# Rebalancing the group-1 z gate, the expert weight splits and the scan start-up between GpSimd, VectorE and TensorE

A Trainium2 kernel in raw Bass, reviewed for correctness before it was run.

## The reference

~~~python
import numpy as np
import jax
import jax.numpy as jnp
def _softmax(x, axis=-1):
    return jax.nn.softmax(x, axis=axis)
def _gelu(x):
    return jax.nn.gelu(x, approximate=True)
def _silu(x):
    return jax.nn.silu(x)
def _sigmoid(x):
    return jax.nn.sigmoid(x)
def _layernorm(x, axis=-1, eps=1e-05):
    m = jnp.mean(x, axis=axis, keepdims=True)
    v = jnp.var(x, axis=axis, keepdims=True)
    return (x - m) / jnp.sqrt(v + eps)
def _scatter_add(tgt, idx, src, axis=0):
    return tgt.at[idx].add(src)
def _segment_sum(src, seg, n):
    return jax.ops.segment_sum(src, seg, n)
kernel_name = 'mk_xattn_ffn_d1_seqx_r8_41d876'
def setup_inputs(seed: int=0):
    np.random.seed(seed)
    _w = jnp.asarray
    def _rec_inputs():
        import jax
        import jax.numpy as jnp
        _rk = jax.random.key(seed)
        x = 4.136e-05 + 0.9999 * jax.random.normal(jax.random.fold_in(_rk, 1), (4, 256, 256), jnp.float32)
        _lenS = 256 - jax.random.randint(jax.random.fold_in(_rk, 7), (4,), 0, max(1, 256 // 4) + 1, jnp.int32)
        _lenS2 = 256 - jax.random.randint(jax.random.fold_in(_rk, 8), (4,), 0, max(1, 256 // 4) + 1, jnp.int32)
        _ctx_1024P = jax.random.normal(jax.random.fold_in(_rk, 11), (4, 16, 128), jnp.float32)
        _ctx_1024c = jax.random.dirichlet(jax.random.fold_in(_rk, 511), 0.3 * jnp.ones((16,), jnp.float32), (4, 256))
        _ctx_1024t = jnp.einsum('bsk,bkd->bsd', _ctx_1024c, _ctx_1024P)
        _ctx_1024t = _ctx_1024t * jax.lax.rsqrt(jnp.mean(jnp.square(_ctx_1024t)) + 1e-12) * 0.953939
        ctx_1024 = -0.000292821 + 1.00034 * (_ctx_1024t + 0.3 * jax.random.normal(jax.random.fold_in(_rk, 611), (4, 256, 128), jnp.float32))
        return (x, ctx_1024)
    x, ctx_1024 = _rec_inputs()
    def _L0_xattn_setup():
        import jax, jax.numpy as jnp
        import numpy as np
        import math
        B, L, DM = (2, 256, 128)
        DS, DC, EXP = (16, 4, 2)
        DI = EXP * DM
        DR = math.ceil(DM / 16)
        DT_MIN, DT_MAX, DT_FLOOR = (0.001, 0.1, 0.0001)
        def _ssm_forward(hidden_states, z, in_proj_w, conv_w, conv_b, x_proj_w, dt_proj_w, dt_proj_b, A_log, D):
            b = hidden_states.shape[0]
            x = jnp.einsum('ed,bld->bel', in_proj_w, hidden_states)
            xp = jnp.pad(x, ((0, 0), (0, 0), (DC - 1, 0)))
            xc = jax.lax.conv_general_dilated(xp, conv_w[:, None, :], window_strides=(1,), padding='VALID', dimension_numbers=('NCH', 'OIH', 'NCH'), feature_group_count=DI)
            u = jax.nn.silu(xc + conv_b[None, :, None])
            x_dbl = jnp.einsum('ke,bel->bkl', x_proj_w, u)
            dt_lo = x_dbl[:, :DR]
            Bm = x_dbl[:, DR:DR + DS]
            Cm = x_dbl[:, DR + DS:]
            delta = jax.nn.softplus(jnp.einsum('er,brl->bel', dt_proj_w, dt_lo) + dt_proj_b[None, :, None])
            A = -jnp.exp(A_log)
            def step(state, xs):
                d_t, B_t, C_t, u_t = xs
                dA = jnp.exp(d_t[..., None] * A)
                state = state * dA + (d_t * u_t)[..., None] * B_t[:, None, :]
                y_t = jnp.einsum('ben,bn->be', state, C_t)
                return (state, y_t)
            xs = (jnp.moveaxis(delta, -1, 0), jnp.moveaxis(Bm, -1, 0), jnp.moveaxis(Cm, -1, 0), jnp.moveaxis(u, -1, 0))
            state0 = jnp.zeros((b, DI, DS), delta.dtype)
            _, ys = jax.lax.scan(step, state0, xs)
            y = jnp.moveaxis(ys, 0, -1)
            y = y + D[None, :, None] * u
            y = y * jax.nn.silu(z)
            return jnp.swapaxes(y, 1, 2)
        key = jax.random.key(seed)
        ks = jax.random.split(key, 8)
        hidden_states = jax.random.normal(ks[0], (B, L, DM), jnp.float32)
        z = jax.random.normal(ks[1], (B, DI, L), jnp.float32)
        in_proj_w = jax.random.normal(ks[2], (DI, DM), jnp.float32) * DM ** (-0.5)
        conv_w = jax.random.normal(ks[3], (DI, DC), jnp.float32) * DC ** (-0.5)
        conv_b = jnp.zeros((DI,), jnp.float32)
        x_proj_w = jax.random.normal(ks[4], (DR + 2 * DS, DI), jnp.float32) * DI ** (-0.5)
        dt_std = DR ** (-0.5)
        dt_proj_w = jax.random.uniform(ks[5], (DI, DR), jnp.float32, -dt_std, dt_std)
        dt = jnp.exp(jax.random.uniform(ks[6], (DI,), jnp.float32) * (math.log(DT_MAX) - math.log(DT_MIN)) + math.log(DT_MIN))
        dt = jnp.clip(dt, DT_FLOOR)
        dt_proj_b = dt + jnp.log(-jnp.expm1(-dt))
        A_log = jnp.log(jnp.broadcast_to(jnp.arange(1, DS + 1, dtype=jnp.float32), (DI, DS)))
        D = jnp.ones((DI,), jnp.float32)
        return dict(hidden_states=hidden_states, z=z, in_proj_w=in_proj_w, conv_w=conv_w, conv_b=conv_b, x_proj_w=x_proj_w, dt_proj_w=dt_proj_w, dt_proj_b=dt_proj_b, A_log=A_log, D=D)
    _L0_xattn_all = _L0_xattn_setup()
    _L0_xattn_in = {k: v for k, v in _L0_xattn_all.items() if k in ('in_proj_w', 'conv_w', 'conv_b', 'x_proj_w', 'dt_proj_w', 'dt_proj_b', 'A_log', 'D')}
    del _L0_xattn_all
    def _L0_ffn_setup():
        import jax, jax.numpy as jnp
        import numpy as np
        E = 8
        TOPK = 2
        H = 256
        I = 512
        B, S = (2, 256)
        def _swiglu(x, gw, uw, dw):
            return jax.nn.silu(x @ gw) * (x @ uw) @ dw
        key = jax.random.key(seed)
        ks = jax.random.split(key, 8)
        s = 1.0 / np.sqrt(H)
        si = 1.0 / np.sqrt(I)
        return {'hidden_states': jax.random.normal(ks[0], (B, S, H), dtype=jnp.float32), 'wg': jax.random.normal(ks[1], (E, H), dtype=jnp.float32) * s, 'gate_w': jax.random.normal(ks[2], (E, H, I), dtype=jnp.float32) * s, 'up_w': jax.random.normal(ks[3], (E, H, I), dtype=jnp.float32) * s, 'down_w': jax.random.normal(ks[4], (E, I, H), dtype=jnp.float32) * si, 'shared_gate_w': jax.random.normal(ks[5], (H, I), dtype=jnp.float32) * s, 'shared_up_w': jax.random.normal(ks[6], (H, I), dtype=jnp.float32) * s, 'shared_down_w': jax.random.normal(ks[7], (I, H), dtype=jnp.float32) * si}
    _L0_ffn_all = _L0_ffn_setup()
    _L0_ffn_in = {k: v for k, v in _L0_ffn_all.items() if k in ('wg', 'gate_w', 'up_w', 'down_w', 'shared_gate_w', 'shared_up_w', 'shared_down_w')}
    del _L0_ffn_all
    return {'x': x, 'ctx_1024': ctx_1024, 'L0_xattn_in_proj_w': _L0_xattn_in['in_proj_w'], 'L0_xattn_conv_w': _L0_xattn_in['conv_w'], 'L0_xattn_conv_b': _L0_xattn_in['conv_b'], 'L0_xattn_x_proj_w': _L0_xattn_in['x_proj_w'], 'L0_xattn_dt_proj_w': _L0_xattn_in['dt_proj_w'], 'L0_xattn_dt_proj_b': _L0_xattn_in['dt_proj_b'], 'L0_xattn_A_log': _L0_xattn_in['A_log'], 'L0_xattn_D': _L0_xattn_in['D'], 'L0_ffn_wg': _L0_ffn_in['wg'], 'L0_ffn_gate_w': _L0_ffn_in['gate_w'], 'L0_ffn_up_w': _L0_ffn_in['up_w'], 'L0_ffn_down_w': _L0_ffn_in['down_w'], 'L0_ffn_shared_gate_w': _L0_ffn_in['shared_gate_w'], 'L0_ffn_shared_up_w': _L0_ffn_in['shared_up_w'], 'L0_ffn_shared_down_w': _L0_ffn_in['shared_down_w']}
def reference(x, ctx_1024, L0_xattn_in_proj_w, L0_xattn_conv_w, L0_xattn_conv_b, L0_xattn_x_proj_w, L0_xattn_dt_proj_w, L0_xattn_dt_proj_b, L0_xattn_A_log, L0_xattn_D, L0_ffn_wg, L0_ffn_gate_w, L0_ffn_up_w, L0_ffn_down_w, L0_ffn_shared_gate_w, L0_ffn_shared_up_w, L0_ffn_shared_down_w):
    import jax
    import jax.numpy as jnp
    def _L0_xattn_ref(hidden_states, z, in_proj_w, conv_w, conv_b, x_proj_w, dt_proj_w, dt_proj_b, A_log, D):
        import jax, jax.numpy as jnp
        import numpy as np
        import math
        B, L, DM = (2, 256, 128)
        DS, DC, EXP = (16, 4, 2)
        DI = EXP * DM
        DR = math.ceil(DM / 16)
        DT_MIN, DT_MAX, DT_FLOOR = (0.001, 0.1, 0.0001)
        def _ssm_forward(hidden_states, z, in_proj_w, conv_w, conv_b, x_proj_w, dt_proj_w, dt_proj_b, A_log, D):
            b = hidden_states.shape[0]
            x = jnp.einsum('ed,bld->bel', in_proj_w, hidden_states)
            xp = jnp.pad(x, ((0, 0), (0, 0), (DC - 1, 0)))
            xc = jax.lax.conv_general_dilated(xp, conv_w[:, None, :], window_strides=(1,), padding='VALID', dimension_numbers=('NCH', 'OIH', 'NCH'), feature_group_count=DI)
            u = jax.nn.silu(xc + conv_b[None, :, None])
            x_dbl = jnp.einsum('ke,bel->bkl', x_proj_w, u)
            dt_lo = x_dbl[:, :DR]
            Bm = x_dbl[:, DR:DR + DS]
            Cm = x_dbl[:, DR + DS:]
            delta = jax.nn.softplus(jnp.einsum('er,brl->bel', dt_proj_w, dt_lo) + dt_proj_b[None, :, None])
            A = -jnp.exp(A_log)
            def step(state, xs):
                d_t, B_t, C_t, u_t = xs
                dA = jnp.exp(d_t[..., None] * A)
                state = state * dA + (d_t * u_t)[..., None] * B_t[:, None, :]
                y_t = jnp.einsum('ben,bn->be', state, C_t)
                return (state, y_t)
            xs = (jnp.moveaxis(delta, -1, 0), jnp.moveaxis(Bm, -1, 0), jnp.moveaxis(Cm, -1, 0), jnp.moveaxis(u, -1, 0))
            state0 = jnp.zeros((b, DI, DS), delta.dtype)
            _, ys = jax.lax.scan(step, state0, xs)
            y = jnp.moveaxis(ys, 0, -1)
            y = y + D[None, :, None] * u
            y = y * jax.nn.silu(z)
            return jnp.swapaxes(y, 1, 2)
        return _ssm_forward(hidden_states, z, in_proj_w, conv_w, conv_b, x_proj_w, dt_proj_w, dt_proj_b, A_log, D)
    def _L0_ffn_ref(hidden_states, wg, gate_w, up_w, down_w, shared_gate_w, shared_up_w, shared_down_w):
        import jax, jax.numpy as jnp
        import numpy as np
        E = 8
        TOPK = 2
        H = 256
        I = 512
        B, S = (2, 256)
        def _swiglu(x, gw, uw, dw):
            return jax.nn.silu(x @ gw) * (x @ uw) @ dw
        b, s, h = hidden_states.shape
        x = hidden_states.reshape(-1, h)
        shared_out = _swiglu(x, shared_gate_w, shared_up_w, shared_down_w)
        logits = x.astype(jnp.float32) @ wg.T
        probs = jax.nn.softmax(logits, axis=-1)
        topw, sel = jax.lax.top_k(probs, TOPK)
        topw = topw / jnp.sum(topw, axis=-1, keepdims=True)
        topw = topw.astype(hidden_states.dtype)
        expert_w = jnp.sum(topw[..., None] * jax.nn.one_hot(sel, E, dtype=topw.dtype), axis=1)
        out = jnp.zeros_like(x)
        for e in range(E):
            y = _swiglu(x, gate_w[e], up_w[e], down_w[e])
            out = out + y * expert_w[:, e:e + 1]
        return (out + shared_out).reshape(b, s, h)
    x = x + _L0_xattn_ref(ctx_1024, _layernorm(x, axis=-1), L0_xattn_in_proj_w, L0_xattn_conv_w, L0_xattn_conv_b, L0_xattn_x_proj_w, L0_xattn_dt_proj_w, L0_xattn_dt_proj_b, L0_xattn_A_log, L0_xattn_D)
    x = x + _L0_ffn_ref(_layernorm(x, axis=-1), L0_ffn_wg, L0_ffn_gate_w, L0_ffn_up_w, L0_ffn_down_w, L0_ffn_shared_gate_w, L0_ffn_shared_up_w, L0_ffn_shared_down_w)
    return x
_drawn_inputs = setup_inputs
def setup_inputs(seed=0):
    import zlib
    import numpy as np
    out = dict(_drawn_inputs(seed))
    spreads = {'L0_xattn_conv_b': (0.0, 0.1), 'L0_xattn_D': (1.0, 0.2)}
    factors = {}
    for name, (base, spread) in spreads.items():
        noise = np.random.default_rng([zlib.crc32(name.encode()), seed]).standard_normal(out[name].shape)
        drawn = base * np.exp(spread * noise) if base else spread * noise
        out[name] = jnp.asarray(drawn.astype(out[name].dtype))
    for name, factor in factors.items():
        out[name] = (out[name] * factor).astype(out[name].dtype)
    return out
~~~

## The kernel before

This version passed the check below.

Parts that the change does not touch are left out, as marked.

~~~python
from contextlib import ExitStack
import concourse.bass as bass
from concourse import mybir
F32 = mybir.dt.float32
F32R = mybir.dt.float32r
BF16 = mybir.dt.bfloat16
I32 = mybir.dt.int32
ALU = mybir.AluOpType
ACT = mybir.ActivationFunctionType
AX_X = mybir.AxisListType.X
P = 128
B = 4
L = 256
TL = L // P
G = 2
GB = B // G
T = GB * L
TT = T // P
DM = 128
H = 256
KH = H // P
NS = 16
DR = 8
DC = 4
I = 512
E = 8
EPS = 1e-5
IC = I // P
X = E + 1
SLOTS = X * IC
UNITS = NS * KH
PAIR = 2 * IC
MATS = 3
MAT_COLS = KH * I
GATE, UP, DOWN = range(MATS)
SUMS_AHEAD = (2, 1)
BC = 2 * NS
PARTS = 3
XP = PARTS * BC + DR
SEED = 0x5F3759DF
CUTS = (2, 4, 6)
EARLY = NS // 4
PAIRS = E // 2
assert UNITS == (E // 2) * PAIR and (I // P) * H == MAT_COLS
C_INW = 0
C_TAPS = C_INW + H
C_IDENT = C_TAPS + DC * H
C_RANK = C_IDENT + P
C_SEL = C_RANK + E
C_CONVB = C_SEL + BC + 1
C_DTB = C_CONVB + KH
C_ALOG = C_DTB + KH
C_D = C_ALOG + KH * NS
C_XPW = C_D + KH
C_WG = C_XPW + KH * XP
C_END = C_WG + KH * E
def build(nc, x, ctx_t, params, dt_w, weights, out):
    with ExitStack() as stack:
        def sb(name, shape, dt=F32):
            return stack.enter_context(nc.sbuf_tensor(name, shape, dt))
        def ps(name, shape):
            return stack.enter_context(nc.psum_tensor(name, shape, F32))
        def sem(name):
            return stack.enter_context(nc.semaphore(name))
# ... lines 65 to 133 left out
        in_wk_done = sem("in_wk_done")
        w_in = [sem(f"w_in{m}") for m in range(MATS)]
        setup_pool, setup_exp, setup_dve = sem("setup_pool"), sem("setup_exp"), sem("setup_dve")
        conv_done = sem("conv_done")
        conv_taken = sem("conv_taken")
        u_done = sem("u_done")
        xdbl_done = sem("xdbl_done")
        dt_rows_done = sem("dt_rows_done")
        rows_hi_done = sem("rows_hi_done")
        rows_done = sem("rows_done")
        dtp_done = sem("dtp_done")
        abs_done = sem("abs_done")
        step_exp_done = sem("step_exp_done")
        step_w_done = sem("step_w_done")
        ln_done = sem("ln_done")
        step_rest_done = sem("step_rest_done")
        step_log_done = sem("step_log_done")
        delta_done = sem("delta_done")
        du_done = sem("du_done")
        z_done = sem("z_done")
        tanh_z_done = sem("tanh_z_done")
        gate2_done = sem("gate2_done")
        acc_ready = sem("acc_ready")
        yg_done = sem("yg_done")
        yt_done = sem("yt_done")
        x2_done = sem("x2_done")
        x2t_done = sem("x2t_done")
        x2_s_done = sem("x2_s_done")
        x2_hi_done = sem("x2_hi_done")
        x2_lo_done = sem("x2_lo_done")
        logits_done = sem("logits_done")
        shifted = sem("shifted")
        exp_done = sem("exp_done")
        out_stored = sem("out_stored")
        pre_link = sem("pre_link")
        post_link = sem("post_link")
        b_done = sem("b_done")
        c_done = sem("c_done")
        decay_done = sem("decay_done")
        drive_done = [sem(f"drive_done{k}") for k in range(KH)]
        b_taken = sem("b_taken")
        scan_done = sem("scan_done")
        part_done = sem("part_done")
        sum_done = [sem(f"sum_done{k}") for k in range(KH)]
# ... lines 178 to 188 left out
        def split_job(r, last):
            at = r % IC
            if at == IC - 1 and last < 1:
                return 2, GATE
            if at < 2 and last < 2:
                return 1, UP + at
            return None
        @block.sync
        def _(sp):
# ... lines 198 to 213 left out
            for first, end in ((1, X), (X, G * X)):
                with sp.Fori(first, end) as n:
                    for m in range(MATS):
                        sp.wait_ge(split_done, (n - 1) * MATS + m + 1)
                        load(n, n if first == 1 else n - X, m)
            for g in range(G):
# ... lines 220 to 224 left out
        def _(pe):
# ... lines 226 to 254 left out
            def spread(g, n, bank, first, done):
                nc.tensor.matmul(bank[:, :], sel[:, bass.ds(n + first, 1)].to_broadcast([PARTS * BC, P]),
                                 rows[g][:, :], start=True, stop=True).then_inc(done, 1)
            def spread_b(g, n):
                pe.wait_ge(drive_done[1], g * NS + n + 1)
                if g == 0:
                    pe.wait_ge(b_taken, n + 1)
                else:
                    pe.wait_ge(drive_done[0], g * NS + n + 1)
                spread(g, n, ps_b, 0, b_done)
            def spread_c(g, n):
                pe.wait_ge(part_done, g * UNITS + n * KH + 2)
                spread(g, n, ps_c, NS, c_done)
            def sum_init():
                pe.wait_ge(acc_ready, 1)
                nc.tensor.matmul(ps_sum[:, :], ident, u[0][:, 0, :], start=True, stop=True, skip_group_check=True)
            def sum_unit(n, odd):
                pe.wait_ge(part_done, n * KH + 3)
                nc.tensor.matmul(ps_sum[:, :], ident, part_odd[:, :] if odd else part[0][:, :], start=False,
                                 stop=True, skip_group_check=True).then_inc(sum_done[0], 1)
            def states_of_0(first, end):
                with pe.Fori(0, (end - first) // 2) as m:
                    for odd in (1, 0):
                        n = m * 2 + (first + 1 - odd)
                        spread_c(0, n)
                        spread_b(0, n + 1)
                        sum_unit(n - 1, 1 - odd)
            def spreads(g, first, end):
                with pe.Fori(first, end) as n:
                    spread_b(g, n)
                    spread_c(g, n)
            def transpose_y(g):
                pe.wait_ge(yg_done, g + 1)
# ... lines 288 to 293 left out
                mm.then_inc(yt_done, 1)
            def transpose_x2(g):
                pe.wait_ge(x2_done, g + 1)
                for k in range(KH):
                    for t in range(TT):
                        mm = nc.tensor.transpose(ps_post[g][k][:, t * P:(t + 1) * P], x2[:, t, k * P:(k + 1) * P], ident)
                mm.then_inc(x2t_done, 1)
            def logits(g):
                pe.wait_ge(x2_s_done, g + 1)
                for t in range(TT):
                    for k in range(KH):
                        mm = nc.tensor.matmul(ps_logits[g][:, t * E:(t + 1) * E], x2_s[:, k, t * P:(t + 1) * P],
                                              wg[:, k, :], start=(t == 0 and k == 0), stop=(k == KH - 1),
                                              skip_group_check=True)
                mm.then_inc(logits_done, 1)
            def gate_up(g, p, r):
                c, at, i = g * SLOTS + p * PAIR + r, r % IC, (r // IC + g) % 2
                if at == 0:
                    pe.wait_ge(split_done, expert(g, p, r) * MATS + UP + 1)
                pe.wait_ge(hid_done, c + 1)
                for bank, m in ((ps_gate[r % 2], GATE), (ps_up[r % 2], UP)):
                    todo = [(w, act, k) for w, act in ((w_hi, x2_hi), (w_hi, x2_lo), (w_lo, x2_hi)) for k in range(KH)]
                    for n, (w, act, k) in enumerate(todo):
                        col = k * I + at * P
                        mm = nc.tensor.matmul(bank[:, :], w[i][m][:, col:col + P], act[g][:, k, :],
                                              start=(n == 0), stop=(n == len(todo) - 1))
                mm.then_inc(gu_done, 1)
            def down(g, p, r):
                c, at, i = g * SLOTS + p * PAIR + r, r % IC, (r // IC + g) % 2
                if at == 0:
                    pe.wait_ge(split_done, expert(g, p, r) * MATS + DOWN + 1)
                    pe.wait_ge(y_taken, expert(g, p, r) + 1)
                pe.wait_ge(hid_lo_done, c + 3)
                for t in range(TT):
                    for n, (h, w) in enumerate(((hid_hi, w_hi), (hid_hi, w_lo), (hid_lo, w_hi))):
                        mm = nc.tensor.matmul(ps_y[t // 2][:, t % 2, :], h[r % 2][:, t * P:(t + 1) * P],
                                              w[i][DOWN][:, at * H:(at + 1) * H],
                                              start=(at == 0 and n == 0 and t % 2 == 0),
                                              stop=(at == IC - 1 and n == 2), skip_group_check=True)
                mm.then_inc(down_done, 1)
            def expert(g, p, r):
                return g * X + p * 2 + r // IC
            def pair(g, p, states):
                for r in range(PAIR):
                    ahead = states and r % KH == 1
                    n = EARLY + p * (PAIR // KH) + (r + 1) // KH
                    if ahead:
                        spread_b(1, n)
                    gate_up(g, p, r + 2)
                    if ahead:
                        spread_c(1, n)
                    down(g, p, r)
            pe.wait_ge(setup_pool, 1)
# ... lines 347 to 354 left out
            pe.wait_ge(setup_pool, 4)
            spreads(0, 0, 1)
            convolve(1, [1])
            spread_b(0, 1)
            sum_init()
            states_of_0(1, CUTS[0] + 1)
            x_proj(1)
            states_of_0(CUTS[0] + 1, CUTS[1] + 1)
            dt_proj(1)
            states_of_0(CUTS[1] + 1, NS - 1)
            spread_c(0, NS - 1)
            pe.wait_ge(rows_done, G)
            pe.wait_ge(b_taken, NS + 1)
            spread_b(1, 0)
            sum_unit(NS - 2, 0)
            sum_unit(NS - 1, 1)
            spread_c(1, 0)
            pe.wait_ge(abs_done, G * KH)
            spreads(1, 1, 2)
            transpose_y(0)
            spreads(1, 2, EARLY - 1)
            transpose_x2(0)
            spread_b(1, EARLY - 1)
            logits(0)
            spread_c(1, EARLY - 1)
            pe.wait_ge(x2_lo_done, 1)
            gate_up(0, 0, 0)
            spreads(1, EARLY, EARLY + 1)
            gate_up(0, 0, 1)
            for g in range(G):
                pair(g, 0, states=g == 0)
                with pe.Fori(1, PAIRS - 1) as p:
                    pair(g, p, states=g == 0)
                for r in range(PAIR):
                    gate_up(g, PAIRS - 1, r + 2)
                    down(g, PAIRS - 1, r)
                    if g == 0 and r == 0:
                        transpose_y(1)
                    if g == 0 and r == 5:
                        transpose_x2(1)
                    if g == 0 and r == 7:
                        logits(1)
                for r in range(IC):
                    if r < 2:
                        gate_up(g, PAIRS, r + 2)
                    elif g + 1 < G:
                        if r == 2:
                            pe.wait_ge(x2_lo_done, g + 2)
                        gate_up(g + 1, 0, r - 2)
                    down(g, PAIRS, r)
        @block.scalar
        def _(act):
            def take_conv(g):
                for k in range(KH):
                    act.wait_ge(conv_done, g * KH + k + 1)
                    if g > 0:
                        act.wait_ge(delta_done, (g - 1) * KH + k + 1)
                    bank = ps_y[k][:, :, :].rearrange("p t h -> p (t h)")
                    nc.scalar.activation(conv_h[:, k, :], bank, ACT.Identity, bias=convb[:, k:k + 1], scale=0.5)
                    nc.scalar.activation(tanh_u[:, k, :], bank, ACT.Tanh, bias=convb[:, k:k + 1],
                                         scale=0.5).then_inc(conv_taken, 1)
            def take_z(g):
                act.wait_ge(z_done, g + 1)
                nc.scalar.activation(tanh_z[:, :, :], z[:, :, :], ACT.Tanh, scale=0.5).then_inc(tanh_z_done, 1)
            def take_rows(g):
                act.wait_ge(xdbl_done, g + 1)
                nc.scalar.copy(dt_rows[:, :], ps_up[0][PARTS * BC:XP, :]).then_inc(dt_rows_done, 1)
                nc.scalar.copy(rows[g][:, :], ps_up[0][0:PARTS * BC, :]).then_inc(rows_hi_done, 1)
            def take_step(g):
# ... lines 424 to 452 left out
            def take_x2(g):
# ... lines 454 to 457 left out
                act.wait_ge(x2_s_done, g + 1)
                nc.scalar.copy(x2_hi[g][:, :, :], x2_s[:, :, :]).then_inc(x2_hi_done, 1)
            def router_exp(g):
                act.wait_ge(shifted, g + 1)
                nc.scalar.activation(prob[:, :, :], logit[:, :, :], ACT.Exp).then_inc(exp_done, 1)
            def split_hi(n, i, m):
                act.wait_ge(w_in[m], (n + 1) * 16)
                if not (isinstance(n, int) and n < 2):
                    if m == DOWN:
                        act.wait_ge(down_done, (n - 1) * IC + 2)
                    else:
                        act.wait_ge(gu_done, (n - 1) * IC)
                nc.scalar.copy(w_hi[i][m][:, :], w_raw[m][:, :]).then_inc(w_hi_done, 1)
            def gate_tanh(g, q, r):
                act.wait_ge(gu_done, g * SLOTS + q + 1)
# ... lines 473 to 513 left out
            for g in range(G):
# ... lines 515 to 519 left out
                for r in range(PAIR):
                    slot(g, PAIRS - 1, r, last=g * (r // IC))
                    if g == 0 and r == 6:
                        take_x2(1)
                for r in range(IC):
                    slot(g, PAIRS, r, last=2 * g)
                    if g == 0 and r == 0:
                        router_exp(1)
        @block.gpsimd
        def _(pool):
            nc.gpsimd.memset(ctx_sb[:, :, 0:DC - 1], 0.0).then_inc(setup_pool, 1)
            for i in range(2):
                nc.gpsimd.memset(decay[i][:, :, 0:1], 0.0).then_inc(setup_pool, 1)
            pool.wait_ge(par_in, 32)
            nc.gpsimd.tensor_copy(sel[:, :], par[0:PARTS * BC, C_SEL:C_CONVB]).then_inc(setup_pool, 1)
            for k in range(KH):
                pool.sem_inc(sum_done[k], SUMS_AHEAD[k])
                pool.sem_inc(drive_done[k], 1)
            pool.sem_inc(hid_lo_done, 2)
            def start_sum(g):
                pool.wait_ge(xdbl_done, g + 1)
                pool.wait_ge(du_done, (g + 1) * KH)
                nc.gpsimd.tensor_tensor(u[g][:, :, :], u[g][:, :, :], d_skip.unsqueeze(2).to_broadcast([P, KH, T]),
                                        ALU.mult).then_inc(acc_ready, 1)
                pool.wait_ge(acc_ready, g + 1)
            def first_drive(n):
                pool.wait_ge(b_taken, n + 2)
                pool.wait_ge(scan_done, n * KH + 1)
                nc.gpsimd.tensor_tensor(drive[0][:, :], du[0][:, 0, :], b_row[:, :], ALU.mult).then_inc(drive_done[0], 1)
            def add_unit(g, n, k):
                pool.wait_ge(part_done, g * UNITS + n * KH + k + 3)
                pool.wait_ge(sum_done[k], g * NS + n + SUMS_AHEAD[k])
                nc.gpsimd.tensor_tensor(u[g][:, k, :], u[g][:, k, :], part[k][:, :], ALU.add).then_inc(sum_done[k], 1)
            def states_of_0(first, end):
                with pool.Fori(first, end) as n:
                    first_drive(n + 1)
                    add_unit(0, n, 1)
            def sums(g, first, end):
                with pool.Fori(first, end) as n:
                    for k in range(KH):
                        add_unit(g, n, k)
            def split_lo(n, i, m):
                pool.wait_ge(w_hi_done, n * MATS + m + 1)
                nc.gpsimd.tensor_tensor(w_lo[i][m][:, :], w_raw[m][:, :], w_hi[i][m][:, :].bitcast(F32),
                                        ALU.subtract).then_inc(split_done, 1)
            def rest_hid(g, q, r):
                pool.wait_ge(hid_hi_done, g * SLOTS + q + 1)
                nc.gpsimd.tensor_tensor(hid_lo[r % 2][:, :], hid[r % 2][:, :], hid_hi[r % 2][:, :].bitcast(F32),
                                        ALU.subtract).then_inc(hid_lo_done, 1)
            def rest_x2(g):
                pool.wait_ge(x2_hi_done, g + 1)
                nc.gpsimd.tensor_tensor(x2_lo[g][:, :, :], x2_s[:, :, :], x2_hi[g][:, :, :].bitcast(F32),
                                        ALU.subtract).then_inc(x2_lo_done, 1)
            def slot(g, p, r, last=0, units=False):
                rest_hid(g, p * PAIR + r, r)
                if split_job(r, last):
                    ahead, m = split_job(r, last)
                    split_lo(g * X + p * 2 + r // IC + ahead, (r // IC + ahead + g) % 2, m)
                if units:
                    add_unit(1, EARLY + p * (PAIR // KH) + r // KH, r % KH)
            for m in range(MATS):
                split_lo(0, 0, m)
            start_sum(0)
            first_drive(0)
            states_of_0(0, CUTS[1])
            split_lo(1, 1, GATE)
            states_of_0(CUTS[1], NS - 1)
            start_sum(1)
            add_unit(0, NS - 1, 1)
            sums(1, 0, 2)
            rest_x2(0)
            sums(1, 2, EARLY)
            for g in range(G):
                for r in range(PAIR):
                    slot(g, 0, r, units=g == 0)
                with pool.Fori(1, PAIRS - 1) as p:
                    for r in range(PAIR):
                        slot(g, p, r, units=g == 0)
                for r in range(PAIR):
                    slot(g, PAIRS - 1, r, last=g * (r // IC))
                    if g == 0 and r == 6:
                        rest_x2(1)
                for r in range(IC):
                    slot(g, PAIRS, r, last=2 * g)
        @block.vector
        def _(dve):
            links = {}
            def link(ins, chain):
                links[chain.name] = links.get(chain.name, 0) + 1
                ins.then_inc(chain, 1)
                dve.wait_ge(chain, links[chain.name])
            def pre(ins):
                link(ins, pre_link)
            def post(ins):
                link(ins, post_link)
            def rsqrt(step):
                y = yi[:, :].bitcast(F32)
                step(nc.vector.tensor_scalar(ve[:, :], mv[:, :, 1], EPS, None, ALU.add))
                step(nc.vector.tensor_scalar(yi[:, :], ve[:, :].bitcast(I32), 1, None, ALU.logical_shift_right))
                step(nc.vector.tensor_scalar(yi[:, :], yi[:, :], -1.0, float(SEED), ALU.mult, ALU.add))
                for _ in range(3):
                    step(nc.vector.scalar_tensor_tensor(out=nr[:, :], in0=y, scalar=-0.5, in1=y, op0=ALU.mult,
                                                        op1=ALU.mult))
                    step(nc.vector.tensor_tensor(nr[:, :], nr[:, :], ve[:, :], ALU.mult))
                    step(nc.vector.scalar_tensor_tensor(out=y, in0=nr[:, :], scalar=1.5, in1=y, op0=ALU.add,
                                                        op1=ALU.mult))
            def moments(g, step):
                for t in range(TT):
# ... lines 628 to 632 left out
            def normed(g, dst):
                for t in range(TT):
                    ins = nc.vector.tensor_scalar(dst(t), x_sb[:, g * GB + t // TL, t % TL, :], mv[:, t, 0:1],
                                                  yi[:, t:t + 1].bitcast(F32), ALU.subtract, ALU.mult)
                return ins
            def pre_norm(g):
                if g > 0:
                    dve.wait_ge(gate2_done, g)
                normed(g, lambda t: z[:, t % TL, (t // TL) * L:(t // TL + 1) * L]).then_inc(z_done, 1)
            def pre_u(g):
                for k in range(KH):
                    dve.wait_ge(conv_taken, g * KH + k + 1)
                    nc.vector.scalar_tensor_tensor(out=u[g][:, k, :], in0=tanh_u[:, k, :], scalar=1.0,
                                                   in1=conv_h[:, k, :], op0=ALU.add, op1=ALU.mult).then_inc(u_done, 1)
            def pre_gate(g):
                dve.wait_ge(tanh_z_done, g + 1)
                nc.vector.scalar_tensor_tensor(out=gate2[g][:, :, :], in0=tanh_z[:, :, :], scalar=1.0,
                                               in1=z[:, :, :], op0=ALU.add, op1=ALU.mult).then_inc(gate2_done, 1)
            def pre_rows(g):
                a, b, c = (slice(n * BC, (n + 1) * BC) for n in range(PARTS))
# ... lines 653 to 658 left out
            def pre_step(g):
                halves = [(k, g * KH + k + 1) for k in range(KH)]
                for k, count in halves:
                    dve.wait_ge(step_exp_done, count)
                    nc.vector.tensor_scalar(step_w[:, k, :], step_e[:, k, :], 1.0, None, ALU.add).then_inc(step_w_done, 1)
                for k, count in halves:
                    dve.wait_ge(step_w_done, count)
                    nc.vector.scalar_tensor_tensor(out=step_e[:, k, :], in0=step_w[:, k, :], scalar=-1.0,
                                                   in1=step_e[:, k, :], op0=ALU.add,
                                                   op1=ALU.subtract).then_inc(step_rest_done, 1)
                for k, count in halves:
# ... lines 670 to 673 left out
                for k, count in halves:
                    dve.wait_ge(step_log_done, count)
                    nc.vector.scalar_tensor_tensor(out=delta[g][:, k, :], in0=step_v[:, k, :], scalar=0.0,
                                                   in1=step_e[:, k, :], op0=ALU.max, op1=ALU.add).then_inc(delta_done, 1)
                for k, count in halves:
                    dve.wait_ge(delta_done, count)
                    nc.vector.tensor_tensor(du[g][:, k, :], delta[g][:, k, :], u[g][:, k, :],
                                            ALU.mult).then_inc(du_done, 1)
            def unit_drive(g, n, k):
                if g == 0:
                    dve.wait_ge(b_taken, n + 2)
                else:
                    dve.wait_ge(b_done, NS + n + 1)
                dve.wait_ge(scan_done, g * UNITS + n * KH + k + 1)
                nc.vector.tensor_tensor(drive[k][:, :], du[g][:, k, :], ps_b[:, :], ALU.mult).then_inc(drive_done[k], 1)
            def unit_scan(g, n, k):
                v = g * UNITS + n * KH + k
                dve.wait_ge(drive_done[k], g * NS + n + 2)
                dve.wait_ge(decay_done, v + 1)
                dve.wait_ge(part_done, v + 1)
                nc.vector.tensor_tensor_scan(state[k][:, :], decay[k][:, :, :].rearrange("p b l -> p (b l)"),
                                             drive[k][:, :], 0.0, ALU.mult, ALU.add).then_inc(scan_done, 1)
            def unit_part(g, n, k, odd=0):
                dve.wait_ge(c_done, g * NS + n + 1)
                dve.wait_ge(scan_done, g * UNITS + n * KH + k + 3)
                dve.wait_ge(sum_done[k], g * NS + n + (1 if g == 0 else SUMS_AHEAD[k]))
                dst = part_odd if odd and k == 0 else part[k]
                nc.vector.tensor_tensor(dst[:, :], state[k][:, :], ps_c[:, :], ALU.mult).then_inc(part_done, 1)
            def units_of_0(first, end):
                dve.wait_ge(du_done, KH)
                with dve.Fori(0, (end - first) // 2) as m:
                    for odd in range(2):
                        n = m * 2 + (first + odd)
                        unit_drive(0, n, 1)
                        for k in range(KH):
                            unit_scan(0, n, k)
                        for k in range(KH):
                            unit_part(0, n, k, odd)
            def units_of_1(first, end):
                dve.wait_ge(du_done, G * KH)
                with dve.Fori(first, end) as n:
                    for step in (unit_drive, unit_scan, unit_part):
                        for k in range(KH):
                            step(1, n, k)
            def post_gate(g):
                for k in range(KH):
                    dve.wait_ge(sum_done[k], (g + 1) * NS + SUMS_AHEAD[k])
                    y = ps_sum[:, :] if (g, k) == (0, 0) else u[g][:, k, :]
                    ins = nc.vector.scalar_tensor_tensor(out=yg[:, k, :], in0=y, scalar=0.5, in1=gate2[g][:, k, :],
                                                         op0=ALU.mult, op1=ALU.mult)
                ins.then_inc(yg_done, 1)
            def post_add(g):
                dve.wait_ge(yt_done, g + 1)
                for b in range(GB):
                    xb = x_sb[:, g * GB + b].rearrange("p t h -> p (t h)")
                    ins = nc.vector.tensor_tensor(xb, xb, ps_post[g][b][:, :], ALU.add)
                post(ins)
            def post_norm(g):
                normed(g, lambda t: x2[:, t, :]).then_inc(x2_done, 1)
            def wide(ap):
                return ap.unsqueeze(2).to_broadcast([P, TT, E])
            ranks = rank.unsqueeze(1).to_broadcast([P, TT, E])
            top, total, first, second, mark, share = (small[:, n, :] for n in range(6))
            def route_exp(g):
                dve.wait_ge(logits_done, g + 1)
                lg = ps_logits[g][:, 0:TT * E].rearrange("p (t e) -> p t e", t=TT)
                post(nc.vector.tensor_reduce(top, lg, AX_X, ALU.max))
                nc.vector.tensor_tensor(logit[:, :, :], lg, wide(top), ALU.subtract).then_inc(shifted, 1)
            def route_first(g):
                dve.wait_ge(exp_done, g + 1)
                post(nc.vector.tensor_reduce(total, prob[:, :, :], AX_X, ALU.add))
                post(nc.vector.reciprocal(total, total))
                post(nc.vector.tensor_tensor(prob[:, :, :], prob[:, :, :], wide(total), ALU.mult))
                post(nc.vector.tensor_reduce(first, prob[:, :, :], AX_X, ALU.max))
                post(nc.vector.tensor_tensor(pick[:, :, :], prob[:, :, :], wide(first), ALU.is_equal))
                post(nc.vector.tensor_tensor(pick[:, :, :], pick[:, :, :], ranks, ALU.mult))
                post(nc.vector.tensor_reduce(mark, pick[:, :, :], AX_X, ALU.max))
                post(nc.vector.tensor_tensor(pick[:, :, :], ranks, wide(mark), ALU.is_equal))
            def route_second(g):
                post(nc.vector.scalar_tensor_tensor(out=rest[:, :, :], in0=pick[:, :, :], scalar=-2.0,
                                                    in1=prob[:, :, :], op0=ALU.mult, op1=ALU.add))
                post(nc.vector.tensor_reduce(second, rest[:, :, :], AX_X, ALU.max))
                post(nc.vector.tensor_tensor(pick2[:, :, :], rest[:, :, :], wide(second), ALU.is_equal))
                post(nc.vector.tensor_tensor(pick2[:, :, :], pick2[:, :, :], ranks, ALU.mult))
                post(nc.vector.tensor_reduce(mark, pick2[:, :, :], AX_X, ALU.max))
                post(nc.vector.tensor_tensor(pick2[:, :, :], ranks, wide(mark), ALU.is_equal))
            def route_weights(g):
                post(nc.vector.tensor_tensor(share, first, second, ALU.add))
                post(nc.vector.tensor_scalar(share, share, 2.0, None, ALU.mult))
                post(nc.vector.reciprocal(share, share))
                post(nc.vector.tensor_tensor(pick[:, :, :], pick[:, :, :], pick2[:, :, :], ALU.add))
                post(nc.vector.tensor_tensor(pick[:, :, :], pick[:, :, :], prob[:, :, :], ALU.mult))
                post(nc.vector.tensor_tensor(wts[g][:, :, :], pick[:, :, :], wide(share), ALU.mult))
            def gate_mul(g, q, r):
                dve.wait_ge(tanh_done, g * SLOTS + q + 1)
                dve.wait_ge(hid_done, g * SLOTS + q + 2)
                nc.vector.scalar_tensor_tensor(out=gated[:, :], in0=tanh_g[r % 2][:, :], scalar=1.0,
                                               in1=ps_gate[r % 2][:, :], op0=ALU.add, op1=ALU.mult).then_inc(gated_done, 1)
            def up_mul(g, q, r):
                dve.wait_ge(gated_done, g * SLOTS + q + 1)
                dve.wait_ge(hid_lo_done, g * SLOTS + q + 1)
                nc.vector.tensor_tensor(hid[r % 2][:, :], gated[:, :], ps_up[r % 2][:, :], ALU.mult).then_inc(hid_done, 1)
            def add_expert(g, e):
                dve.wait_ge(down_done, g * SLOTS + e * IC + IC + 2)
# ... lines 778 to 783 left out
            def slot(g, p, r, units=False):
# ... lines 785 to 789 left out
                if r % IC == 1:
                    if isinstance(p, int) and p == 0 and r == 1:
                        if g > 0:
                            add_expert(g - 1, E)
# ... lines 794 to 799 left out
            for k in range(KH):
                half = slice(k * P, (k + 1) * P)
                nc.vector.tensor_tensor(in_wk[:, :, half], taps[:, :, half],
                                        in_w[:, half].unsqueeze(1).to_broadcast([P, DC, P]),
                                        ALU.mult).then_inc(in_wk_done, 1)
            dve.wait_ge(par_in, 32)
            nc.vector.tensor_scalar(convb[:, :], par[:, C_CONVB:C_DTB], 0.5, None, ALU.mult).then_inc(setup_dve, 1)
            dve.wait_ge(setup_exp, 1)
            nc.vector.tensor_scalar(a_neg[:, :, :], a_neg[:, :, :], -1.0, None, ALU.mult).then_inc(setup_dve, 1)
            for s, n in ((hid_done, 2), (down_done, 2), (scan_done, 2), (part_done, 2), (y_taken, 1)):
                dve.sem_inc(s, n)
# ... lines 811 to 817 left out
            moments(1, pre)
            rsqrt(pre)
            pre_rows(0)
            pre_gate(0)
            pre_step(0)
            pre_norm(1)
            units_of_0(0, CUTS[0])
            pre_u(1)
            units_of_0(CUTS[0], CUTS[1])
            pre_rows(1)
            units_of_0(CUTS[1], CUTS[2])
            pre_step(1)
            units_of_0(CUTS[2], NS)
            units_of_1(0, 1)
            post_gate(0)
            units_of_1(1, 2)
            post_add(0)
            moments(0, post)
            rsqrt(post)
            post_norm(0)
            units_of_1(2, EARLY)
            pre_gate(1)
            route_exp(0)
            route_first(0)
            route_second(0)
            route_weights(0)
            for g in range(G):
                for r in range(PAIR):
                    slot(g, 0, r, units=g == 0)
                    if g == 1 and r == 0:
                        route_weights(1)
                with dve.Fori(1, PAIRS - 1) as p:
                    for r in range(PAIR):
                        slot(g, p, r, units=g == 0)
                for r in range(PAIR):
                    slot(g, PAIRS - 1, r)
                    if g == 0 and r == 0:
                        post_gate(1)
                    if g == 0 and r == 1:
                        post_add(1)
                    if g == 0 and r == 2:
                        moments(1, post)
                    if g == 0 and r == 3:
                        rsqrt(post)
                    if g == 0 and r == 4:
                        post_norm(1)
                for r in range(IC):
                    slot(g, PAIRS, r)
                    if g == 0 and r == 0:
                        route_exp(1)
                    if g == 0 and r == 2:
                        route_first(1)
                    if g == 0 and r == 3:
                        route_second(1)
            add_expert(G - 1, E)
def kernel(x, ctx_1024, L0_xattn_in_proj_w, L0_xattn_conv_w, L0_xattn_conv_b, L0_xattn_x_proj_w,
# ... lines 874 to 878 left out
    def halves(a):
        a = np.asarray(a).reshape(-1, P, int(np.prod(np.shape(a)[1:], dtype=int)))
        return a.transpose(1, 0, 2).reshape(P, -1)
    xp = np.asarray(L0_xattn_x_proj_w).T
    xp = np.concatenate([xp[:, DR:]] * PARTS + [xp[:, :DR]], axis=1)
    sel = np.zeros((P, BC + 1), np.float32)
    sel[:PARTS * BC, :BC] = np.tile(np.eye(BC, dtype=np.float32), (PARTS, 1))
    params = np.concatenate([
        np.asarray(L0_xattn_in_proj_w).T, np.tile(np.asarray(L0_xattn_conv_w).T.reshape(1, -1), (P, 1)),
        np.eye(P, dtype=np.float32),
        np.tile(np.arange(E, 0, -1, dtype=np.float32), (P, 1)), sel,
# ... lines 890 to 903 left out
    args = [nc.dram_tensor(name, a.shape, mybir.dt.from_np(a.dtype), kind="ExternalInput").ap()
            for name, a in arrays.items()]
    args.append(nc.dram_tensor("out", (B, L, H), F32, kind="ExternalOutput").ap())
# ... lines 907 to 910 left out
~~~

## The change

The change takes work off the critical path around the state scan and the start of the expert phase. The second group's z gate moves from VectorE to GpSimd as a multiply and an add. GpSimd issues the first drive product ahead of the skip-term multiply and postpones the first DOWN weight split until some states have run. TensorE starts the first gate matmuls as soon as the high part of the normalized activations exists, taking the low-part products last, and the router arithmetic is spread over the first expert slots.

~~~diff
--- before.py
+++ after.py
@@ -152,8 +152,9 @@
         du_done = sem("du_done")
         z_done = sem("z_done")
         tanh_z_done = sem("tanh_z_done")
         gate2_done = sem("gate2_done")
+        gated_z_done = sem("gated_z_done")
         acc_ready = sem("acc_ready")
         yg_done = sem("yg_done")
         yt_done = sem("yt_done")
         x2_done = sem("x2_done")
@@ -311,11 +312,13 @@
                 if at == 0:
                     pe.wait_ge(split_done, expert(g, p, r) * MATS + UP + 1)
                 pe.wait_ge(hid_done, c + 1)
                 for bank, m in ((ps_gate[r % 2], GATE), (ps_up[r % 2], UP)):
-                    todo = [(w, act, k) for w, act in ((w_hi, x2_hi), (w_hi, x2_lo), (w_lo, x2_hi)) for k in range(KH)]
+                    todo = [(w, act, k) for w, act in ((w_hi, x2_hi), (w_lo, x2_hi), (w_hi, x2_lo)) for k in range(KH)]
                     for n, (w, act, k) in enumerate(todo):
                         col = k * I + at * P
+                        if isinstance(p, int) and (p, r, m, n) == (0, 0, GATE, 2 * KH):
+                            pe.wait_ge(x2_lo_done, g + 1)
                         mm = nc.tensor.matmul(bank[:, :], w[i][m][:, col:col + P], act[g][:, k, :],
                                               start=(n == 0), stop=(n == len(todo) - 1))
                 mm.then_inc(gu_done, 1)
             def down(g, p, r):
@@ -373,12 +376,11 @@
             spreads(1, 1, 2)
             transpose_y(0)
             spreads(1, 2, EARLY - 1)
             transpose_x2(0)
-            spread_b(1, EARLY - 1)
+            spreads(1, EARLY - 1, EARLY)
             logits(0)
-            spread_c(1, EARLY - 1)
-            pe.wait_ge(x2_lo_done, 1)
+            pe.wait_ge(x2_hi_done, 1)
             gate_up(0, 0, 0)
             spreads(1, EARLY, EARLY + 1)
             gate_up(0, 0, 1)
             for g in range(G):
@@ -398,9 +400,9 @@
                     if r < 2:
                         gate_up(g, PAIRS, r + 2)
                     elif g + 1 < G:
                         if r == 2:
-                            pe.wait_ge(x2_lo_done, g + 2)
+                            pe.wait_ge(x2_hi_done, g + 2)
                         gate_up(g + 1, 0, r - 2)
                     down(g, PAIRS, r)
         @block.scalar
         def _(act):
@@ -565,8 +567,13 @@
             def rest_hid(g, q, r):
                 pool.wait_ge(hid_hi_done, g * SLOTS + q + 1)
                 nc.gpsimd.tensor_tensor(hid_lo[r % 2][:, :], hid[r % 2][:, :], hid_hi[r % 2][:, :].bitcast(F32),
                                         ALU.subtract).then_inc(hid_lo_done, 1)
+            def pre_gate_1():
+                pool.wait_ge(tanh_z_done, 2)
+                nc.gpsimd.tensor_tensor(tanh_z[:, :, :], tanh_z[:, :, :], z[:, :, :], ALU.mult).then_inc(gated_z_done, 1)
+                pool.wait_ge(gated_z_done, 1)
+                nc.gpsimd.tensor_tensor(gate2[1][:, :, :], tanh_z[:, :, :], z[:, :, :], ALU.add).then_inc(gate2_done, 1)
             def rest_x2(g):
                 pool.wait_ge(x2_hi_done, g + 1)
                 nc.gpsimd.tensor_tensor(x2_lo[g][:, :, :], x2_s[:, :, :], x2_hi[g][:, :, :].bitcast(F32),
                                         ALU.subtract).then_inc(x2_lo_done, 1)
@@ -576,20 +583,23 @@
                     ahead, m = split_job(r, last)
                     split_lo(g * X + p * 2 + r // IC + ahead, (r // IC + ahead + g) % 2, m)
                 if units:
                     add_unit(1, EARLY + p * (PAIR // KH) + r // KH, r % KH)
-            for m in range(MATS):
-                split_lo(0, 0, m)
+            split_lo(0, 0, GATE)
+            split_lo(0, 0, UP)
+            first_drive(0)
             start_sum(0)
-            first_drive(0)
-            states_of_0(0, CUTS[1])
+            states_of_0(0, CUTS[2])
+            split_lo(0, 0, DOWN)
             split_lo(1, 1, GATE)
-            states_of_0(CUTS[1], NS - 1)
+            states_of_0(CUTS[2], NS - 1)
             start_sum(1)
             add_unit(0, NS - 1, 1)
             sums(1, 0, 2)
+            pre_gate_1()
+            sums(1, 2, 3)
             rest_x2(0)
-            sums(1, 2, EARLY)
+            sums(1, 3, EARLY)
             for g in range(G):
                 for r in range(PAIR):
                     slot(g, 0, r, units=g == 0)
                 with pool.Fori(1, PAIRS - 1) as p:
@@ -715,8 +725,9 @@
                     for step in (unit_drive, unit_scan, unit_part):
                         for k in range(KH):
                             step(1, n, k)
             def post_gate(g):
+                dve.wait_ge(gate2_done, g + 1)
                 for k in range(KH):
                     dve.wait_ge(sum_done[k], (g + 1) * NS + SUMS_AHEAD[k])
                     y = ps_sum[:, :] if (g, k) == (0, 0) else u[g][:, k, :]
                     ins = nc.vector.scalar_tensor_tensor(out=yg[:, k, :], in0=y, scalar=0.5, in1=gate2[g][:, k, :],
@@ -835,18 +846,18 @@
             moments(0, post)
             rsqrt(post)
             post_norm(0)
             units_of_1(2, EARLY)
-            pre_gate(1)
             route_exp(0)
-            route_first(0)
-            route_second(0)
-            route_weights(0)
             for g in range(G):
                 for r in range(PAIR):
                     slot(g, 0, r, units=g == 0)
-                    if g == 1 and r == 0:
-                        route_weights(1)
+                    if g == 0 and r == 0:
+                        route_first(0)
+                    if g == 0 and r == 1:
+                        route_second(0)
+                    if r == 2:
+                        route_weights(g)
                 with dve.Fori(1, PAIRS - 1) as p:
                     for r in range(PAIR):
                         slot(g, p, r, units=g == 0)
                 for r in range(PAIR):
~~~

## The check

The check is the build for the chip, then a run in the instruction-level simulator with its race detector on. The run must end, and the outputs must be finite and agree with the reference within bounds. The ways it can end:

A. it passes
B. a data race: two accesses to the same memory (SBUF, PSUM or DRAM) that nothing orders, a PSUM bank conflict among them
C. a semaphore race: a wait that different increments can meet, or an increment or clear that is not ordered with a wait and can change what the wait sees
D. deadlock or hang: instructions wait on each other for ever, whether the build finds the cycle, the simulator stops, or the run times out
E. NaN or inf turns up in an output or on the way
F. wrong values: finite, but they differ from the reference by more than the check allows
G. a read of memory that was never written or still holds another tile's data, or an access out of bounds
H. the build refuses the kernel: no space, an operand or instruction that the hardware rules do not allow, or a check of the builder such as low-precision accumulation
I. the chip stops the program with an error

## The review, before the run

**1. GpSimd start-up: `du[0]`, the place that deserves the least trust.**
- `first_drive(0)` now runs before `start_sum(0)`. It reads `du[0][:, 0, :]`, which VectorE writes at the end of `pre_step(0)` with `.then_inc(du_done, 1)`.
- Its own waits are `pool.wait_ge(b_taken, n + 2)` and `pool.wait_ge(scan_done, n * KH + 1)`, so with n = 0 they are 2 and 1.
- `scan_done` is preset to 2 by `dve.sem_inc` during setup, well before `pre_step(0)`, so that wait orders nothing about `du`.
- `b_taken` counts the copies of `ps_b` into `b_row`. The first copy needs `spread_b(0, 0)`, which needs `drive_done[1] >= 1` (preset) and the `rows` of group 0.
- VectorE makes those rows in `pre_rows(0)`, before `pre_gate(0)` and `pre_step(0)`. The row spread can therefore finish while the softplus chain is still running.
- If ScalarE copies B only after a decay, that gives `delta_done`. The `du` multiplies still come after both deltas.
- Before the change, `pool.wait_ge(du_done, (g + 1) * KH)` inside `start_sum(0)` stood in front of this read. It now stands behind it. VectorE's `units_of_0` has its own `du_done` wait, which does not help GpSimd.
- Nothing shown orders the VectorE write before the GpSimd read. An unseen `du_done` wait on ScalarE or TensorE ahead of the first B copy would close it. If the read comes first in time, it also picks up unwritten bytes.
- Later calls `first_drive(n + 1)` follow `start_sum(0)` and are covered.

**2. `gate2_done` with two producers.**
- VectorE makes it 1 and GpSimd makes it 2. GpSimd waits `tanh_z_done >= 2`, which needs `z_done >= 2`. `pre_norm(1)` waits `gate2_done >= 1` first, so the increments are ordered.
- `post_gate(1)` waits for 2. Safe.

**3. `pre_gate_1` data.**
- The in-place multiply of `tanh_z` is followed by `pool.wait_ge(gated_z_done, 1)` before it is read. `z` has no writer after `pre_norm(1)`.
- `tanh*z + z` equals `(tanh+1)*z` up to rounding. Safe.

**4. Deadlock through GpSimd.**
- `unit_part(1, 2, 0)` needs `sum_done[0] >= 20`, which is 2 + 16 + 2. `sums(1, 0, 2)` supplies it before `pre_gate_1`.
- Part n = 3 needs the sum of n = 2, which now precedes `rest_x2(0)`.
- ScalarE's `take_z(1)` must already precede anything behind VectorE's old `pre_gate(1)`, so waiting for it here closes no cycle through that work.

**5. `spreads(1, EARLY - 1, EARLY)` before `logits(0)`.**
- `spread_c(1, 3)` needs `part_done >= 40`, which is 2 preset + 32 + 6, so the parts through n = 2. None depends on the logits. Safe.

**6. `x2_lo` inside `gate_up`.**
- The reordered `todo` first uses `x2_lo` at n = 4 = `2 * KH`, exactly where the new wait stands.
- It fires for `gate_up(0, 0, 0)` with count 1 and `gate_up(1, 0, 0)` with count 2. Later calls follow on TensorE.
- `x2_hi` is covered by `x2_hi_done` 1 and 2. Overwriting `x2_s` for group 1 still follows TensorE's low-part wait.
- `start` and `stop` still fall on the first and last product.

**7. `split_done`.**
- The order stays GATE 0, UP 0, DOWN 0, GATE 1, so every count keeps its meaning.
- The DMA reload of DOWN waits longer for 3. Its consumer is a later slot, and `down(0, 0, 0)` waits for 3. No cycle.

**8. Router.**
- `route_weights(g)` after slot 2 precedes the first `add_expert(g, 0)` at r = 5. `add_expert(0, E)` at g = 1, r = 1 does not need `wts[1]`.
- `ps_logits[0]` is still read in `route_exp(0)`, ahead of slot 0.

**9. Build and numerics.**
- One-trip loops already existed. The GpSimd operands added are SBUF fp32. The reordered sums change only rounding.

Chances: A 0.18, B 0.67, C 0.03, D 0.03, E 0.03, F 0.01, G 0.04, H 0.01, I 0.00.
Forecast: B.

## The result

The version failed with a data race.

~~~text
RaceCondition: Single-core race (core 0)
READ(du0) without proper synchronization with prior op WRITE(du0) which is DVE instruction #64, but this READ is only synchronized with DVE instructions through #63.
Prior Instruction I-3649 : DVE TensorTensor wait:S[delta_done]>=1 out=[dt.float32@du0_set:[[1024, 128], [1, 512]]] in=[dt.float32@delta0_set:[[1024, 128], [1, 512]], dt.float32@u0_set:[[1024, 128], [1, 512]]] op=AluOpType.mult  update:S[du_done]++1
Current Instruction I-3023 :  PL TensorTensor wait:S[scan_done]>=1 out=[dt.float32@drive0_set:[[512, 128], [1, 512]]] in=[dt.float32@du0_set:[[1024, 128], [1, 512]], dt.float32@b_row_set:[[512, 128], [1, 512]]] op=AluOpType.mult  update:S[drive_done0]++1
~~~

## The repair

A later version passed the same check. Against the failing version:

~~~diff
--- before.py
+++ after.py
@@ -580,18 +580,19 @@
             def slot(g, p, r, last=0, units=False):
                 rest_hid(g, p * PAIR + r, r)
                 if split_job(r, last):
                     ahead, m = split_job(r, last)
                     split_lo(g * X + p * 2 + r // IC + ahead, (r // IC + ahead + g) % 2, m)
                 if units:
                     add_unit(1, EARLY + p * (PAIR // KH) + r // KH, r % KH)
             split_lo(0, 0, GATE)
             split_lo(0, 0, UP)
+            pool.wait_ge(du_done, KH)
             first_drive(0)
             start_sum(0)
             states_of_0(0, CUTS[2])
             split_lo(0, 0, DOWN)
             split_lo(1, 1, GATE)
             states_of_0(CUTS[2], NS - 1)
             start_sum(1)
             add_unit(0, NS - 1, 1)
             sums(1, 0, 2)
~~~

## Why

**The two accesses**

The reported write carries `wait:S[delta_done]>=1`, writes `du0` from `delta0` and `u0`, and updates `du_done`. In `pre_step(g)` the counts come from `halves = [(k, g * KH + k + 1) for k in range(KH)]`. A count of 1 means g = 0 and k = 0, so this is the first multiply of the last loop in `pre_step(0)`.

The reported read is a Pool TensorTensor with `wait:S[scan_done]>=1`. It takes `du0` and `b_row` and writes `drive0`. The wait in `first_drive(n)` is `pool.wait_ge(scan_done, n * KH + 1)`, so a value of 1 means n = 0. This is the straight-line `first_drive(0)`.

**Why nothing orders them**

`first_drive` waits only on `b_taken` and `scan_done`. For n = 0 the `scan_done` target of 1 is already met by the preset of 2 from `dve.sem_inc`. The wait on VectorE's product is in `start_sum(g)`: `pool.wait_ge(du_done, (g + 1) * KH)`, which is 2 for g = 0.

Before the change the order was `start_sum(0)`, then `first_drive(0)`. The wait meant for the skip-term multiply therefore also covered the read of `du[0]`. The change swapped the two calls, and the read lost that cover.

Some order does reach GpSimd, as the tool says: it is synchronized "through #63". In code order the instruction before the first `du` multiply is the second `delta` write. A chain through `delta_done`, ScalarE and `b_taken` would give that result and would stop one instruction short of #64. The lines that copy B are left out, so this chain is an inference.

**The repair**

The added line is `pool.wait_ge(du_done, KH)`, directly before `first_drive(0)`. `du_done` rises to 1 with the k = 0 multiply and to 2 with the k = 1 multiply. Waiting for 2 therefore means that both halves are complete.

This is a real wait on the producer's completion, so it cures the fault and does not merely silence the check. The new order of `first_drive(0)` before the skip multiply is kept. The later version passed.

`first_drive(0)` reads only half 0, so a wait for 1 would be enough by the counts. That variant is not run. The `du_done` wait inside `start_sum(0)` is now redundant, but the same line also serves `start_sum(1)`, where it asks for 4.

**What had no part in it**

The repair leaves these as they were, and the version passed with them:
- `pre_gate_1` and the second producer of `gate2_done`
- the reordered `todo` with its `x2_lo_done` wait
- the `x2_hi_done` waits
- the postponed DOWN split
- the spread and router moves

**What is not settled**

The message reports a missing order. It does not say whether any value was wrong.

## On a chip

It could do harm: the Trainium skill, "Trainium Architecture — The Big Picture", says the engines run in parallel, synchronize only through semaphores, and that unsynchronized access to the same memory is a real hazard. If GpSimd read first, the drive for state 0 of half 0 in group 0 would be built from old bytes and the scan would carry the error into the output. Whether the timing on a chip would let that happen is not shown.

## The review in hindsight

The review was right. The deciding step was to list what `first_drive(0)` itself waits on, put n = 0 into both waits, and notice that the `du_done` wait "stood in front of this read. It now stands behind it."

It also foresaw how far the remaining order reaches: "If ScalarE copies B only after a decay, that gives `delta_done`. The `du` multiplies still come after both deltas." That agrees with the tool's "through #63".

One small gap is real. In tracing the first copy of B it named `drive_done[1] >= 1` and the rows, but not `pe.wait_ge(b_taken, n + 1)`, which asks for 1 in `spread_b(0, 0)`. Where that first count comes from is in lines left out, so the chain was not fully closed. The review allowed that an unseen `du_done` wait could save the read; the tool shows that the order reaching GpSimd, wherever that count comes from, ends at #63.

## What to carry to other kernels

When a call moves ahead of another on the same engine, list every wait inside the call it passed and ask which later reads and writes relied on those waits. Give each moved instruction its own check: for every input, find the wait on its producer, for the output, the wait on the earlier readers and writers of those bytes, and discount waits that a preset already meets. A chain that reaches an earlier instruction of the producing engine does not cover the next one; here it stopped exactly one instruction short.
